# A change to a kernel

A Trainium2 kernel in raw Bass. Each change is traced through the code before it is run; then its result is given, and at the end why.

## The inputs

The reference program's inputs, by name, type and shape:

~~~text
x: float32 [8, 256, 512]
ctx_2048: float32 [8, 256, 512]
L0_ffn_w1: float32 [2048, 512]
L0_ffn_w2: float32 [512, 2048]
~~~

## The kernel

This version passes the check below. Parts that the changes do not touch are left out, as marked.

~~~python
from contextlib import ExitStack
import concourse.bass as bass
from concourse import mybir
P = 128
B, D, T = 8, 256, 512
HEADS, HD = 8, 32
NT = D // P
GH = P // HD
KC = T // P
STEPS = NT * KC
UNITS = 2 * STEPS
F = 2048
TILES = B * NT
FC = F // P
WP = 1024
WPIECES = KC * F // WP
EPS_LN, EPS_Q, EPS_N = 1e-5, 1e-5, 1e-12
ALPHA = 5.0
OPERAND = 2.0 ** 6
LN_SCALE = 2.0 ** 18
ROUND = 1.5 * 2.0 ** 23
TAG = 16384.0
def build(nc, x, ctx, ctx_t, w1_t, w2_t, out):
    f32, bf16, f16, i16 = mybir.dt.float32, mybir.dt.bfloat16, mybir.dt.float16, mybir.dt.int16
    ALU, ACT, AX = mybir.AluOpType, mybir.ActivationFunctionType, mybir.AxisListType
# ... lines 26 to 28 left out
    w1_v = w1_t.rearrange("(c p) (h n) -> c h p n", p=P, n=WP)
    w2_v = w2_t.rearrange("(m c p) n -> m p c n", p=P, c=WP // T)
    out_v = out.rearrange("b (t p) n -> (b t) p n", p=P)
    es = ExitStack()
    with es:
        def sb(name, shape, dt):
            return es.enter_context(nc.sbuf_tensor(name, shape, dt))
        def ps(name, shape, dt):
            return es.enter_context(nc.psum_tensor(name, shape, dt))
        def sem(name):
            return es.enter_context(nc.semaphore(name))
        y_all = sb("y_all", [P, TILES, T], f32)
        mean_all = sb("mean_all", [P, TILES], f32)
        var_all = sb("var_all", [P, TILES], f32)
        rstd_all = sb("rstd_all", [P, TILES], f32)
        rest_all = sb("rest_all", [P, TILES], f32)
        w1q = sb("w1q", [P, KC * F], bf16)
        w2q = sb("w2q", [P, FC * T], bf16)
        ident = sb("ident", [P, P], bf16)
        ones = sb("ones", [P, HD], f32)
# ... lines 49 to 55 stand in the diff
        parts = sb("parts", [P, 4, NT, T], f16)
        stacks = [sb(f"stacks{i}", [P, 2, GH, NT, T], f16) for i in range(2)]
        probs = [sb(f"probs{i}", [P, GH, T], f32) for i in range(2)]
        rden = [sb(f"rden{g}", [P, T], f32) for g in range(NT)]
        dfix = sb("dfix", [P, T], f32)
        onum = sb("onum", [P, T], f32)
        stats = sb("stats", [P, NT, 6], f32)
        mv = sb("mv", [P, NT, 2], f32)
        ve = sb("ve", [P, NT], f32)
        rs0 = sb("rs0", [P, NT], f32)
        rs1 = sb("rs1", [P, NT], f32)
# ... lines 67 to 79 stand in the diff
        hint = t_view[:, 0:F]
        hint_low = hint.bitcast(bf16).rearrange("p (n two) -> p n two", two=2)[:, :, 0]
        h_view = t_view[:, F:2 * F].bitcast(bf16)
        hqt = [h_view[:, i * F:(i + 1) * F].rearrange("p (c r) -> p c r", r=P) for i in range(2)]
        xqt = [probs[i][:, 0, 0:T // 2].bitcast(bf16).rearrange("p (c r) -> p c r", r=P) for i in range(2)]
        zrow = sb("zrow", [P, T], f32)
        zint = sb("zint", [P, T], f32)
        xq = [sb(f"xq{i}", [P, T], bf16) for i in range(2)]
# ... lines 88 to 94 left out
        big = ps("big", [P, 4, T], f32)
        slot = [big[:, 0:2, :], big[:, 2:4, :]]
        acc = ps("acc", [P, 2, T], f32)
        den = ps("den", [P, 2, T], f32)
# ... lines 99 to 105 stand in the diff
        consts_v = sem("consts_v")
# ... lines 107 to 121 stand in the diff
        rden_ready = sem("rden_ready")
        acc_taken = sem("acc_taken")
        rows_ready = sem("rows_ready")
        rest_ready = sem("rest_ready")
        act_own = sem("act_own")
        dve_own = sem("dve_own")
        pool_own = sem("pool_own")
        w_in = [sem(f"w_in{i}") for i in range(4)]
        w_summed = sem("w_summed")
        wsum_ready = sem("wsum_ready")
# ... lines 132 to 139 stand in the diff
        xqt_ready = sem("xqt_ready")
        h_done = sem("h_done")
        gelu_done = sem("gelu_done")
        hint_ready = sem("hint_ready")
        ht_done = sem("ht_done")
        hqt_ready = sem("hqt_ready")
# ... lines 146 to 160 stand in the diff
                body(2 * i + 1, 1, 0)
            body(TILES - 2, 0, 1)
            body(TILES - 1, 1, 2)
        class Own:
            def __init__(self, eng, s, base):
                self.eng, self.s, self.n, self.base = eng, s, 0, base
            def add(self, ins):
                self.n += 1
                ins.then_inc(self.s, 1)
            def wait(self):
                self.eng.wait_ge(self.s, self.base + self.n)
# ... lines 172 to 186 stand in the diff
                sp.dma_start(y_all[:, tiles, :], x_v[:, tiles, :]).then_inc(x_in[n], 16)
            def load_context(b, par):
                sp.dma_start(kin[par][:, :, :], ctx_at(b)).then_inc(ctx_in[par], 16)
            def load_values(b, par):
                sp.dma_start(vin[par][:, :, :], ctx_t_at(b)).then_inc(v_in[par], 16)
            def ctx_at(b):
                return ctx_v[b] if isinstance(b, int) else ctx_v[bass.ds(b, 1)].rearrange("o p t n -> (o p) t n")
            def ctx_t_at(b):
                return ctx_t_v[b] if isinstance(b, int) else ctx_t_v[bass.ds(b, 1)].rearrange("o p c d -> (o p) c d")
            def stack(b, par):
                sp.wait_ge(high_ready, 2 * b + 2)
                sp.wait_ge(low_ready, 2 * b + 2)
# ... lines 199 to 238 stand in the diff
                if isinstance(t, int):
                    sp.dma_start(out_v[t], y_all[:, t, :]).then_inc(stored, 16)
                else:
                    sp.dma_start(out_v[bass.ds(t, 1)].rearrange("o p n -> (o p) n"), tile_of(y_all, t)).then_inc(stored, 16)
            over_tiles(sp, store)
            sp.wait_ge(stored, 16 * TILES)
        @block.gpsimd
        def _(pool):
            nc.gpsimd.memset(ident[:, :], 0.0).then_inc(consts, 1)
            nc.gpsimd.memset(round_col[:, :], ROUND).then_inc(consts, 1)
# ... lines 249 to 311 stand in the diff
            def own_at(base):
                return Own(act, act_own, base)
            def rstd(b, own):
                act.wait_ge(var_ready, b + 1)
# ... lines 316 to 331 stand in the diff
                own.wait()
                nc.scalar.activation(rden[g][:, :], rden[g][:, :], ACT.Exp, scale=-1.0).then_inc(rden_ready, 1)
            def exps(b, step, place):
                act.wait_ge(probs_used, STEPS * b + step + 1)
                for u in range(2):
                    e = 2 * step + u
                    act.wait_ge(scores_ready, UNITS * b + e + 1)
                    nc.scalar.activation(probs[step % 2][:, 2 * u:2 * u + 2, :], slot[place[e]], ACT.Exp,
                                         scale=ALPHA / OPERAND ** 2).then_inc(probs_ready, 1)
            def rows_estimate(n, tiles, own):
                act.wait_ge(rows_ready, tiles.stop)
                own.add(nc.scalar.activation(rest_all[:, tiles], var_all[:, tiles], ACT.Ln))
                own.wait()
                nc.scalar.activation(rest_all[:, tiles], rest_all[:, tiles], ACT.Exp,
# ... lines 346 to 388 stand in the diff
            def take_xt(t, par):
                act.wait_ge(xt_done, t + 1)
                nc.scalar.activation(xqt[par][:, :, :], xt_ps.rearrange("p (c r) -> p c r", r=P),
                                     ACT.Copy).then_inc(xqt_ready, 1)
            def gelu(t, par):
                for n in range(4):
                    act.wait_ge(h_done, 4 * t + n + 1)
                    nc.scalar.activation(gel[par][:, bass.ts(n, T)], big[:, n, :], ACT.Gelu,
                                         scale=cs1[par][:, :]).then_inc(gelu_done, 1)
            def take_ht(t, par):
                for n in range(2):
                    act.wait_ge(ht_done, 2 * t + n + 1)
                    src = ht_ps[:, n * F // 2:(n + 1) * F // 2].bitcast(i16).rearrange("p (c r) -> p c r", r=P)
# ... lines 402 to 412 left out
            over_tiles(act, tile)
        @block.tensor
        def _(pe):
# ... lines 416 to 424 stand in the diff
                for j in range(2):
                    h = 2 * u + j
                    mm = nc.tensor.matmul(where[:, j, :], stacks[par][:, 1, h, g, bass.ts(c, P)],
                                          stacks[par][:, 0, h, g, :], start=True, stop=True)
                mm.then_inc(scores_ready, 1)
            def values(b, par, step):
                g, c = step // KC, step % KC
                pe.wait_ge(probs_ready, UNITS * b + 2 * step + 2)
                if c == 0:
                    if g == 0:
                        pe.wait_ge(v_in[par], 16 + 8 * (b - par))
                    pe.wait_ge(acc_taken, NT * b + g + 1)
                for j in range(GH):
                    h = GH * g + j
                    nc.tensor.matmul(acc[HD * j:HD * j + HD, g, :], vin[par][:, c, HD * h:HD * h + HD],
                                     probs[step % 2][:, j, :], start=(c == 0), stop=(c == KC - 1))
                for j in range(GH):
                    mm = nc.tensor.matmul(den[HD * j:HD * j + HD, g, :], ones[:, :],
                                          probs[step % 2][:, j, :], start=(c == 0), stop=(c == KC - 1))
                mm.then_inc(probs_used, 1)
            sums(0, 1, slot[0])
            sums(0, 0, slot[1])
            pe.wait_ge(sums_taken, 1)
# ... lines 448 to 458 stand in the diff
                    k = place[what[1]]
                    if held[k][0] == "e":
                        pe.wait_ge(probs_ready, UNITS * b + held[k][1] + 1)
                    else:
                        pe.wait_ge(sums_taken, 2 * (b + 2) + {"k": 1, "q": 2}[held[k][1]])
                    held[k] = what
                    return slot[k]
                for s in range(STEPS):
# ... lines 467 to 479 stand in the diff
            def transpose_x(t, par):
                pe.wait_ge(yq_ready, t + 1)
                for c in range(KC):
                    mm = nc.tensor.transpose(xt_ps[:, bass.ts(c, P)], xq[par][:, bass.ts(c, P)], ident[:, :])
                mm.then_inc(xt_done, 1)
            def hidden(t, par, first=False):
                pe.wait_ge(xqt_ready, t + 1)
                for n in range(4):
                    if not first:
                        pe.wait_ge(gelu_done, 4 * t - 4 + n + 1)
                    for c in range(KC):
                        mm = nc.tensor.matmul(big[:, n, :], xqt[par][:, c, :],
                                              w1q[:, c * F + n * T:c * F + (n + 1) * T],
                                              start=(c == 0), stop=(c == KC - 1))
                    mm.then_inc(h_done, 1)
            def transpose_h(t, first=False):
                pe.wait_ge(hint_ready, t + 1)
                for n in range(2):
                    for k in range(8):
                        c = 8 * n + k
                        mm = nc.tensor.transpose(ht_ps[:, bass.ts(c, P)], hint_low[:, bass.ts(c, P)], ident[:, :])
                    mm.then_inc(ht_done, 1)
            def result(t, par):
                for c in range(FC):
                    if c % 8 == 0:
                        pe.wait_ge(hqt_ready, 2 * t + c // 8 + 1)
                    if c == 0:
                        pe.wait_ge(out_ready, t + 1)
                    mm = nc.tensor.matmul(out_ps, hqt[par][:, c, :], w2q[:, bass.ts(c, T)],
                                          start=(c == 0), stop=(c == FC - 1))
                mm.then_inc(out_done, 1)
            pe.wait_ge(acc_taken, 2 + 2 * B)
# ... lines 512 to 519 stand in the diff
                transpose_h(t)
                if left < 1:
                    pe.wait_ge(xqt_ready, t + 2)
                    transpose_x(t + 2, par)
                result(t, par)
            over_tiles(pe, tile)
        @block.vector
# ... lines 527 to 542 stand in the diff
                own.add(last)
                own.wait()
                nc.vector.tensor_scalar(ve[:, :], mv[:, :, 1], EPS_LN, None, ALU.add).then_inc(var_ready, 1)
            def newton_rsqrt(y1, y0, v, own):
                own.add(nc.vector.tensor_tensor(y1, y0, y0, ALU.mult))
                own.wait()
                own.add(nc.vector.scalar_tensor_tensor(out=y1, in0=y1, scalar=-0.5, in1=v, op0=ALU.mult, op1=ALU.mult))
# ... lines 550 to 577 stand in the diff
                nc.vector.tensor_tensor(dfix[:, :], den[:, g, :], rden[g][:, :], ALU.mult)
                nc.vector.tensor_tensor(onum[:, :], acc[:, g, :], rden[g][:, :], ALU.mult).then_inc(acc_taken, 1)
                dve.wait_ge(acc_taken, n + 3)
                own.add(nc.vector.scalar_tensor_tensor(out=dfix[:, :], in0=dfix[:, :], scalar=2.0, in1=onum[:, :],
                                                       op0=ALU.subtract, op1=ALU.mult))
                own.wait()
                y = tile_of(y_all, n)
                own.add(nc.vector.tensor_tensor(y, y, dfix[:, :], ALU.subtract))
                own.wait()
                dve.sem_inc(passed, 1)
                own.add(nc.vector.bn_stats(stats2[:, :], y))
                own.wait()
                dve.sem_inc(passed, 1)
                own.add(nc.vector.bn_aggr(mv2[:, :], stats2[:, :]))
                own.wait()
                nc.vector.tensor_copy(mean_all[:, bass.ds(n, 1)], mv2[:, 0:1])
                nc.vector.tensor_scalar(var_all[:, bass.ds(n, 1)], mv2[:, 1:2], EPS_LN, None,
                                        ALU.add).then_inc(rows_ready, 1)
                dve.wait_ge(rows_ready, n + 1)
# ... lines 597 to 642 stand in the diff
                own.add(nc.vector.tensor_scalar(zrow[:, :], tile_of(y_all, t), mean_all[:, bass.ds(t, 1)],
                                                rstd_all[:, bass.ds(t, 1)], ALU.subtract, ALU.mult))
                own.wait()
                own.add(nc.vector.tensor_reduce(zmax[:, :], zrow[:, :], AX.X, ALU.max, apply_absolute_value=True))
                own.wait()
                own.add(nc.vector.tensor_scalar(zmax[:, :], zmax[:, :], EPS_Q, None, ALU.max))
                own.wait()
                nc.vector.tensor_scalar(cs1[par][:, :], zmax[:, :], wmean[:, 0:1], 1.0 / 127.0, ALU.mult, ALU.mult)
                own.add(nc.vector.reciprocal(zscale[:, :], zmax[:, :]))
                own.wait()
                own.add(nc.vector.tensor_scalar(zscale[:, :], zscale[:, :], 127.0, None, ALU.mult))
                own.wait()
                own.add(nc.vector.tensor_scalar(zint[:, :], zrow[:, :], zscale[:, :], ROUND, ALU.mult, ALU.add))
                own.wait()
                nc.vector.tensor_scalar(xq[par][:, :], zint[:, :], -ROUND, None, ALU.add).then_inc(yq_ready, 1)
                dve.wait_ge(yq_ready, t + 1)
            def quantise_hidden(t, par, own, first=False):
                for n in range(2):
                    dve.wait_ge(gelu_done, 4 * t + 2 * n + 2)
                    last = nc.vector.tensor_reduce(hmaxp[:, n:n + 1], gel[par][:, bass.ts(n, F // 2)], AX.X, ALU.max,
                                                   apply_absolute_value=True)
                own.add(last)
                own.wait()
                own.add(nc.vector.tensor_scalar(hmax[:, :], hmaxp[:, 0:1], hmaxp[:, 1:2], EPS_Q, ALU.max, ALU.max))
                own.wait()
                nc.vector.tensor_scalar(cs2[par][:, :], hmax[:, :], wmean[:, 1:2], 1.0 / 127.0, ALU.mult, ALU.mult)
                own.add(nc.vector.reciprocal(hsc[:, :], hmax[:, :]))
                own.wait()
                own.add(nc.vector.tensor_scalar(hsc[:, :], hsc[:, :], 127.0, None, ALU.mult))
                own.wait()
                if not first:
                    dve.wait_ge(ht_done, 2 * t)
                nc.vector.tensor_scalar(hint, gel[par], hsc[:, :], ROUND + TAG, ALU.mult, ALU.add).then_inc(hint_ready, 1)
# ... lines 676 to 681 left out
            def tile(t, par, left):
# ... lines 683 to 690 left out
                nc.vector.scalar_tensor_tensor(out=y, in0=out_ps, scalar=cs2[par][:, :], in1=y,
                                               op0=ALU.mult, op1=ALU.add).then_inc(out_ready, 1)
# ... lines 693 to 710 left out
~~~

## The check

Each version is built for the chip and then run in the instruction-level simulator with its race detector on. The run must end, and the outputs must be finite and agree with the reference within bounds. A version can fail by a data race, a semaphore race, a deadlock, NaN or inf, wrong values, a read of memory that it has not written, or a refusal by the build. The simulator fills memory that was never written with NaN and refuses most reads of bytes that still belong to an earlier tile. The race detector takes semaphore waits and drains, with what follows from them, as order. Queue order serves between TensorE's matmuls and transposes, except in the row-tile case below; on another engine it does not order a compute instruction's write after an earlier compute instruction's read, whatever the distance. It also counts as data races, when nothing orders them, two engines on one PSUM bank and 32-partition quadrant, reads included; two matmuls from different row tiles of one tiling mode into one bank and quadrant; and two Pool instructions in which different Q7 cores both read or both write the same 16 partitions, the cores being counted from each operand's start partition. A wait on an engine's compute instruction covers its earlier compute instructions. Most reads of SBUF or PSUM bytes last written under another tensor's name are refused, padding included.

## Change 1, to the kernel above

~~~diff
--- before.py
+++ after.py
@@ -49,7 +49,7 @@
         head_sum = sb("head_sum", [P, P], f32)
         kin = [sb(f"kin{i}", [P, NT, T], f32) for i in range(2)]
         vin = [sb(f"vin{i}", [P, KC, D], f32) for i in range(2)]
-        xn = sb("xn", [P, NT, T], f32)
+        xn = [sb(f"xn{i}", [P, NT, T], f32) for i in range(2)]
         sq = [sb(f"sq{s}", [P, NT, T], f32) for s in range(2)]
         msum = [sb(f"msum{s}", [P, NT, T], f32) for s in range(2)]
         rn = [sb(f"rn{s}", [P, NT, T], f32) for s in range(2)]
@@ -67,13 +67,14 @@
         stats2 = sb("stats2", [P, 6], f32)
         mv2 = sb("mv2", [P, 2], f32)
         wraw = sb("wraw", [P, 4, WP], f32)
-        wint = sb("wint", [P, WP], f32)
         round_col = sb("round_col", [P, 1], f32)
-        wabs = sb("wabs", [P, 2, WPIECES], f32)
+        wabs = sb("wabs", [P, 2, 2], f32)
+        wabs_all = sb("wabs_all", [P, 2, 2], f32)
         wsum = sb("wsum", [P, 2], f32)
         wtot = sb("wtot", [P, 2], f32)
         wmean = sb("wmean", [P, 2], f32)
         wscale = sb("wscale", [P, 2], f32)
+        first_squares = [probs[s][:, 0:NT, :] for s in range(2)]
         g_view = stacks[0][:, :, :, :, :].rearrange("p s h t n -> p (s h t n)").bitcast(f32)
         gel = [g_view[:, 0:F], g_view[:, F:2 * F]]
         t_view = stacks[1][:, :, :, :, :].rearrange("p s h t n -> p (s h t n)").bitcast(f32)
@@ -99,7 +100,7 @@
         xt_ps = acc[:, 0, 0:T // 2].bitcast(bf16)
         out_ps = acc[:, 1, :]
         ht_ps = den[:, :, :].rearrange("p a n -> p (a n)").bitcast(bf16)
-        x_in = [sem(f"x_in{i}") for i in range(3)]
+        x_in = [sem(f"x_in{i}") for i in range(4)]
         ctx_in = [sem(f"ctx_in{i}") for i in range(2)]
         v_in = [sem(f"v_in{i}") for i in range(2)]
         consts = sem("consts")
@@ -107,15 +108,15 @@
         var_ready = sem("var_ready")
         rstd_ready = sem("rstd_ready")
         xn_ready = sem("xn_ready")
-        squares_ready = sem("squares_ready")
+        squares_ready = [sem(f"squares_ready{s}") for s in range(2)]
         sums_ready = sem("sums_ready")
         sums_taken = sem("sums_taken")
         rnorm_ready = sem("rnorm_ready")
-        rsq_ready = sem("rsq_ready")
+        vy2_ready = [sem(f"vy2_ready{s}") for s in range(2)]
         unit_ready = sem("unit_ready")
         high_ready = sem("high_ready")
         low_ready = sem("low_ready")
-        stacked = sem("stacked")
+        stacked = [sem(f"stacked{u}") for u in range(2)]
         scores_ready = sem("scores_ready")
         probs_ready = sem("probs_ready")
         probs_used = sem("probs_used")
@@ -132,8 +133,8 @@
         wtot_ready = sem("wtot_ready")
         wmean_ready = sem("wmean_ready")
         wscale_ready = sem("wscale_ready")
-        w_read = sem("w_read")
-        w_ready = sem("w_ready")
+        w_ready_v = sem("w_ready_v")
+        w_ready_p = sem("w_ready_p")
         passed = sem("passed")
         yq_ready = sem("yq_ready")
         xt_done = sem("xt_done")
@@ -146,15 +147,22 @@
         out_done = sem("out_done")
         out_ready = sem("out_ready")
         stored = sem("stored")
-        PREPARE, NEXT, LAST = range(3)
-        PAIRS = (B - 2) // 2
+        LOOPED = B - 4
+        LOOP = 0
         FPAIRS = (TILES - 2) // 2
+        assert LOOPED == KC
         def over_batches(eng, body):
-            with eng.Fori(0, PAIRS) as i:
-                body(2 * i, 0, PREPARE, i)
-                body(2 * i + 1, 1, PREPARE, i)
-            body(B - 2, 0, NEXT, PAIRS)
-            body(B - 1, 1, LAST, PAIRS)
+            with eng.Fori(0, LOOPED // 2) as i:
+                body(2 * i, 0, LOOP)
+                body(2 * i + 1, 1, LOOP)
+            for b in range(LOOPED, B):
+                body(b, b % 2, b)
+        def prepares(kind):
+            return kind + 2 < B
+        def begins(kind):
+            return kind + 3 < B
+        def has_next(kind):
+            return kind + 1 < B
         def over_tiles(eng, body):
             with eng.Fori(0, FPAIRS) as i:
                 body(2 * i, 0, 0)
@@ -172,15 +180,17 @@
         def tile_of(buf, n):
             return buf[:, n, :] if isinstance(n, int) else buf[:, bass.ds(n, 1), :].rearrange("p o n -> p (o n)")
         block = es.enter_context(nc.Block())
-        K_STEP, Q_STEP = 1, 4
+        K_STEP, Q_STEP = 0, 2
         def slots(kind):
             order = []
             for step in range(STEPS):
-                if step < STEPS - 1 or kind != LAST:
+                if step < STEPS - 1 or has_next(kind):
                     order += [2 * step + 2, 2 * step + 3]
-                if kind == PREPARE and step in (K_STEP, Q_STEP):
+                if prepares(kind) and step in (K_STEP, Q_STEP):
                     order.append("k" if step == K_STEP else "q")
             return {0: 0, 1: 1} | {what: n % 2 for n, what in enumerate(order)}
+        def buffer_of(j):
+            return j % 4, j // WPIECES, j % WPIECES
         @block.sync
         def _(sp):
             def load_x(n, tiles):
@@ -199,40 +209,54 @@
                 for h in range(GH):
                     for quad, (qs, ks) in enumerate(((0, 2), (1, 2), (0, 3), (1, 3))):
                         sp.dma_start(stacks[par][HD * quad:HD * quad + HD, :, h, :, :],
-                                     parts[HD * h:HD * h + HD, qs:ks + 1:ks - qs, :, :]).then_inc(stacked, 16)
-            def load_piece(buf, m, b, half, pair):
+                                     parts[HD * h:HD * h + HD, qs:ks + 1:ks - qs, :, :]).then_inc(stacked[h // 2], 16)
+            def load_piece(buf, m, n, half):
                 dst = wraw[:, buf, :]
                 if m == 0:
-                    src = w1_v[pair, half] if isinstance(pair, int) else \
-                        w1_v[bass.ds(pair, 1), half].rearrange("o p n -> (o p) n")
+                    src = w1_v[n, half] if isinstance(n, int) else \
+                        w1_v[bass.ds(n, 1), half].rearrange("o p n -> (o p) n")
                     sp.dma_start(dst, src).then_inc(w_in[buf], 16)
                 else:
-                    src = w2_v[b] if isinstance(b, int) else w2_v[bass.ds(b, 1)].rearrange("o p c n -> (o p) c n")
+                    src = w2_v[n] if isinstance(n, int) else w2_v[bass.ds(n, 1)].rearrange("o p c n -> (o p) c n")
                     sp.dma_start(dst.rearrange("p (c n) -> p c n", n=T), src).then_inc(w_in[buf], 16)
+            def load_second(j):
+                buf, m, n = buffer_of(j)
+                load_piece(buf, m, n if m else n // 2, n % 2)
+            load_x(0, slice(0, NT))
             load_context(0, 0)
-            load_x(0, slice(0, NT))
+            load_x(1, slice(NT, 2 * NT))
             load_context(1, 1)
-            load_x(1, slice(NT, 2 * NT))
             load_values(0, 0)
-            load_x(2, slice(2 * NT, TILES))
-            for j in range(2 * WPIECES):
-                if j == 4:
-                    stack(0, 0)
-                if j >= 4:
-                    sp.wait_ge(w_summed, j - 3)
-                load_piece(j % 4, j % 2, j // 2, j // 2 % 2, j // 4)
-            sp.wait_ge(w_summed, 2 * WPIECES)
-            def body(b, par, kind, pair):
-                if kind == PREPARE:
-                    sp.wait_ge(unit_ready, 2 * b + 2)
-                    load_context(b + 2, par)
-                if kind != LAST:
+            load_x(2, slice(2 * NT, 3 * NT))
+            load_x(3, slice(3 * NT, TILES))
+            stack(0, 0)
+            sp.wait_ge(unit_ready, 1)
+            load_context(2, 0)
+            def body(b, par, kind):
+                if begins(kind):
+                    sp.wait_ge(unit_ready, 2 * b + 3)
+                    load_context(b + 3, 1 - par)
+                if kind == LOOP:
+                    sp.wait_ge(w_summed, 2 * b + 1)
+                    for m in range(2):
+                        for half in range(2):
+                            load_piece(2 * m + half, m, 2 * b + half if m else b, half)
+                if has_next(kind):
+                    sp.wait_ge(scores_ready, UNITS * b + 2)
+                    stack(b + 1, 1 - par)
                     sp.wait_ge(probs_used, 2 + STEPS * b)
                     load_values(b + 1, 1 - par)
-                    stack(b + 1, 1 - par)
-                sp.wait_ge(w_read, 2 * b + 2)
-                for m in range(2):
-                    load_piece(2 * par + m, m, b, par, pair)
+                if kind == B - 3:
+                    sp.wait_ge(w_summed, 1 + 2 * LOOPED)
+                    for j in range(4):
+                        load_second(j)
+                if kind == B - 2:
+                    for j in range(4, 2 * WPIECES):
+                        if j % 4 == 3:
+                            sp.wait_ge(w_ready_p, j // 4)
+                        else:
+                            sp.wait_ge(w_ready_v, 3 * (j // 4 - 1) + j % 4 + 1)
+                        load_second(j)
             over_batches(sp, body)
             def store(t, par, _):
                 sp.wait_ge(out_ready, t + 2)
@@ -249,63 +273,72 @@
             pool.wait_ge(consts, 1)
             nc.gpsimd.affine_select(out=ident[:, :], in_=ident[:, :], compare_op=ALU.not_equal, fill=1.0,
                                     base=0, pattern=[[-1, P]], channel_multiplier=1).then_inc(consts, 1)
-            def squares(b, s, src):
-                nc.gpsimd.tensor_tensor(sq[s][:, :, :], src[:, :, :], src[:, :, :],
-                                        ALU.mult).then_inc(squares_ready, 1)
-            def squares_k(b, par):
+            def squares(b, s, src, dst):
+                nc.gpsimd.tensor_tensor(dst, src[:, :, :], src[:, :, :], ALU.mult).then_inc(squares_ready[s], 1)
+            def squares_k(b, par, dst):
                 pool.wait_ge(ctx_in[par], 8 * (b - par) + 16)
-                squares(b, 1, kin[par])
-            def squares_q(b):
+                squares(b, 1, kin[par], dst)
+            def squares_q(b, par, dst):
                 pool.wait_ge(xn_ready, b + 1)
-                squares(b, 0, xn)
-            def rsq(b, s):
+                squares(b, 0, xn[par], dst)
+            def vy2(b, s, own):
                 pool.wait_ge(rnorm_ready, 2 * b + (2 - s))
-                nc.gpsimd.tensor_tensor(sq[s][:, :, :], rn[s][:, :, :], rn[s][:, :, :],
-                                        ALU.mult).then_inc(rsq_ready, 1)
+                own.add(nc.gpsimd.tensor_tensor(sq[s][:, :, :], rn[s][:, :, :], rn[s][:, :, :], ALU.mult))
+                own.wait()
+                nc.gpsimd.tensor_tensor(sq[s][:, :, :], sq[s][:, :, :], msum[s][:, :, :],
+                                        ALU.mult).then_inc(vy2_ready[s], 1)
             def low(b, s):
                 pool.wait_ge(high_ready, 2 * b + (2 - s))
                 nc.gpsimd.tensor_tensor(parts[:, 2 * s + 1, :, :], rn[s][:, :, :], parts[:, 2 * s, :, :],
                                         ALU.subtract).then_inc(low_ready, 1)
-            def weights(b, par, m, dst):
-                pool.wait_ge(w_in[2 * par + m], 8 * (b - par) + 16 * 5)
-                pool.sem_inc(passed, 1)
-                nc.gpsimd.tensor_scalar(wint[:, :], wraw[:, 2 * par + m, :], wscale[:, m:m + 1], ROUND,
-                                        ALU.mult, ALU.add).then_inc(w_read, 1)
-                pool.wait_ge(w_read, 4 + 2 * b + m + 1)
-                pool.sem_inc(passed, 1)
-                nc.gpsimd.tensor_scalar(wint[:, :], wint[:, :], ROUND + 1.0, ROUND - 1.0,
-                                        ALU.min, ALU.max).then_inc(pool_own, 1)
-                pool.wait_ge(pool_own, 2 * b + m + 1)
-                nc.gpsimd.tensor_tensor(dst[:, bass.ds(WP * b, WP)], wint[:, :],
-                                        round_col[:, :].to_broadcast([P, WP]), ALU.subtract).then_inc(w_ready, 1)
-                pool.wait_ge(w_ready, 2 * b + m + 1)
-            squares_k(0, 0)
-            squares_q(0)
-            rsq(0, 1)
-            rsq(0, 0)
+            def ternary(j, own):
+                buf, m, n = buffer_of(j)
+                piece = wraw[:, buf, :]
+                pool.wait_ge(w_in[buf], 16 * (LOOPED + j // 4 + 1))
+                own.add(nc.gpsimd.tensor_scalar(piece, piece, wscale[:, m:m + 1], ROUND, ALU.mult, ALU.add))
+                own.wait()
+                own.add(nc.gpsimd.tensor_scalar(piece, piece, ROUND + 1.0, ROUND - 1.0, ALU.min, ALU.max))
+                own.wait()
+                nc.gpsimd.tensor_tensor((w1q, w2q)[m][:, bass.ts(n, WP)], piece,
+                                        round_col[:, :].to_broadcast([P, WP]), ALU.subtract).then_inc(w_ready_p, 1)
+            own = Own(pool, pool_own, 0)
+            squares_k(0, 0, sq[1][:, :, :])
+            squares_k(1, 1, first_squares[1])
+            squares_q(1, 1, first_squares[0])
+            vy2(0, 1, own)
             low(0, 1)
             low(0, 0)
-            squares_k(1, 1)
-            squares_q(1)
-            rsq(1, 1)
-            rsq(1, 0)
+            vy2(1, 1, own)
+            pool.wait_ge(unit_ready, 3)
+            squares_k(2, 0, sq[1][:, :, :])
             low(1, 1)
             low(1, 0)
-            pool.wait_ge(wsum_ready, 1)
-            nc.gpsimd.partition_all_reduce(wtot[:, :], wsum[:, :], P, bass.bass_isa.ReduceOp.add).then_inc(wtot_ready, 1)
-            pool.wait_ge(wscale_ready, 1)
-            def body(b, par, kind, _):
-                if kind == PREPARE:
-                    squares_k(b + 2, par)
-                    squares_q(b + 2)
-                weights(b, par, 0, w1q)
-                if kind == PREPARE:
-                    rsq(b + 2, 1)
-                weights(b, par, 1, w2q)
-                if kind == PREPARE:
-                    rsq(b + 2, 0)
+            squares_q(2, 0, sq[0][:, :, :])
+            N_FIRST, N_BATCH = own.n, 2
+            peeled = Own(pool, pool_own, N_FIRST + N_BATCH * LOOPED)
+            def body(b, par, kind):
+                own = Own(pool, pool_own, N_FIRST + N_BATCH * b) if kind == LOOP else peeled
+                if prepares(kind):
+                    vy2(b + 2, 1, own)
+                    vy2(b + 2, 0, own)
                     low(b + 2, 1)
+                    if begins(kind):
+                        squares_k(b + 3, 1 - par, sq[1][:, :, :])
                     low(b + 2, 0)
+                    if begins(kind):
+                        squares_q(b + 3, 1 - par, sq[0][:, :, :])
+                if kind == LOOP:
+                    assert own.n == N_BATCH
+                if kind == LOOPED:
+                    pool.wait_ge(wsum_ready, 1)
+                    nc.gpsimd.partition_all_reduce(wtot[:, :], wsum[:, :], P,
+                                                   bass.bass_isa.ReduceOp.add).then_inc(wtot_ready, 1)
+                if kind == B - 2:
+                    pool.wait_ge(wscale_ready, 1)
+                if kind >= B - 2:
+                    for j in range(WPIECES * (kind - (B - 2)), WPIECES * (kind - (B - 2) + 1)):
+                        if buffer_of(j)[0] == 3:
+                            ternary(j, own)
             over_batches(pool, body)
         @block.scalar
         def _(act):
@@ -316,16 +349,14 @@
                 own.add(nc.scalar.activation(rs0[:, :], ve[:, :], ACT.Ln))
                 own.wait()
                 nc.scalar.activation(rs0[:, :], rs0[:, :], ACT.Exp, scale=-0.5).then_inc(rstd_ready, 1)
-            def norm_estimate(b, s, own):
+            def norm_log(b, s, own):
+                if not isinstance(b, int) or b > 0:
+                    act.wait_ge(low_ready, 2 * (b - 1) + (2 - s))
                 act.wait_ge(sums_taken, 2 * b + (2 - s))
                 own.add(nc.scalar.activation(rn[s][:, :, :], msum[s][:, :, :], ACT.Ln, scale=LN_SCALE))
+            def norm_estimate(s, own):
                 own.wait()
                 nc.scalar.activation(rn[s][:, :, :], rn[s][:, :, :], ACT.Exp, scale=-0.5).then_inc(rnorm_ready, 1)
-            def high(b, s):
-                act.wait_ge(unit_ready, 2 * b + (2 - s))
-                if not isinstance(b, int) or b > 0:
-                    act.wait_ge(stacked, 256 * b)
-                nc.scalar.activation(parts[:, 2 * s, :, :], rn[s][:, :, :], ACT.Copy).then_inc(high_ready, 1)
             def group_tail(b, g, own):
                 act.wait_ge(probs_used, 2 + STEPS * b + KC * (g + 1))
                 own.add(nc.scalar.activation(rden[g][:, :], den[:, g, :], ACT.Ln))
@@ -346,43 +377,47 @@
                                      scale=-0.5).then_inc(rest_ready, 1)
             nc.scalar.preload_act_table_set("natural_log_exp_and_others")
             own = Own(act, act_own, 0)
-            for b in range(2):
-                rstd(b, own)
-                norm_estimate(b, 1, own)
-                norm_estimate(b, 0, own)
-                high(b, 1)
-                high(b, 0)
+            rstd(0, own)
+            norm_log(0, 1, own)
+            norm_estimate(1, own)
+            rstd(1, own)
+            norm_log(0, 0, own)
+            norm_estimate(0, own)
+            rstd(2, own)
+            for s in (1, 0):
+                norm_log(1, s, own)
+                norm_estimate(s, own)
             for step in range(2):
-                exps(0, step, slots(PREPARE))
-            N_FIRST = own.n
-            N_TAILS, N_BATCH = 2, 2 + 3
-            def body(b, par, kind, _):
-                own = Own(act, act_own, N_FIRST + (N_BATCH * b if kind == PREPARE else
-                                                   N_BATCH * (B - 2) + N_TAILS * (b - (B - 2))))
+                exps(0, step, slots(LOOP))
+            N_FIRST, N_BATCH = own.n, 2 + 2 + 1
+            peeled = Own(act, act_own, N_FIRST + N_BATCH * LOOPED)
+            def body(b, par, kind):
+                own = Own(act, act_own, N_FIRST + N_BATCH * b) if kind == LOOP else peeled
                 place = slots(kind)
                 for step in range(2, STEPS):
-                    if kind == PREPARE:
-                        if step == 2:
-                            rstd(b + 2, own)
+                    if prepares(kind):
                         if step == K_STEP + 2:
-                            norm_estimate(b + 2, 1, own)
+                            norm_log(b + 2, 1, own)
+                        if step == K_STEP + 3:
+                            norm_estimate(1, own)
                         if step == Q_STEP + 2:
-                            norm_estimate(b + 2, 0, own)
-                        if step == 7:
-                            high(b + 2, 1)
-                    if step == 5:
+                            norm_log(b + 2, 0, own)
+                        if step == Q_STEP + 3:
+                            norm_estimate(0, own)
+                    if step == 6:
                         group_tail(b, 0, own)
+                    if step == 7 and begins(kind):
+                        rstd(b + 3, own)
                     exps(b, step, place)
-                if kind != LAST:
+                if has_next(kind):
                     exps(b + 1, 0, place)
                 group_tail(b, 1, own)
-                if kind != LAST:
+                if has_next(kind):
                     exps(b + 1, 1, place)
-                if kind == PREPARE:
-                    high(b + 2, 0)
-                assert own.n == (N_BATCH if kind == PREPARE else N_TAILS)
+                if kind == LOOP:
+                    assert own.n == N_BATCH
             over_batches(act, body)
-            own = Own(act, act_own, N_FIRST + N_BATCH * (B - 2) + 2 * N_TAILS)
+            own = peeled
             rows_estimate(0, slice(0, TILES - 2), own)
             rows_estimate(1, slice(TILES - 2, TILES), own)
             nc.scalar.preload_act_table_set("gelu_and_others")
@@ -416,9 +451,10 @@
             pe.wait_ge(consts, 3)
             pe.wait_ge(consts_v, 1)
             def sums(b, s, where):
-                pe.wait_ge(squares_ready, 2 * b + (2 - s))
+                pe.wait_ge(squares_ready[s], b + 1)
+                src = first_squares[s] if isinstance(b, int) and b == 1 else sq[s]
                 for t in range(NT):
-                    mm = nc.tensor.matmul(where[:, t, :], head_sum[:, :], sq[s][:, t, :], start=True, stop=True)
+                    mm = nc.tensor.matmul(where[:, t, :], head_sum[:, :], src[:, t, :], start=True, stop=True)
                 mm.then_inc(sums_ready, 1)
             def scores(par, step, u, where):
                 g, c = step // KC, step % KC
@@ -448,11 +484,11 @@
             sums(1, 1, slot[0])
             pe.wait_ge(sums_taken, 2)
             sums(1, 0, slot[1])
-            pe.wait_ge(stacked, 256)
             for u in range(2):
+                pe.wait_ge(stacked[u], 128)
                 pe.wait_ge(sums_taken, u + 3)
                 scores(0, 0, u, slot[u])
-            def body(b, par, kind, _):
+            def body(b, par, kind):
                 held = {0: ("e", 0), 1: ("e", 1)}
                 place = slots(kind)
                 def next_slot(what):
@@ -467,13 +503,13 @@
                     if s < STEPS - 1:
                         for u in range(2):
                             scores(par, s + 1, u, next_slot(("e", 2 * s + 2 + u)))
-                    elif kind != LAST:
-                        pe.wait_ge(stacked, 256 * (b + 2))
+                    elif has_next(kind):
                         for u in range(2):
+                            pe.wait_ge(stacked[u], 128 * (b + 2))
                             scores(1 - par, 0, u, next_slot(("e", UNITS + u)))
-                    if kind == PREPARE and s == K_STEP:
+                    if prepares(kind) and s == K_STEP:
                         sums(b + 2, 1, next_slot(("s", "k")))
-                    if kind == PREPARE and s == Q_STEP:
+                    if prepares(kind) and s == Q_STEP:
                         sums(b + 2, 0, next_slot(("s", "q")))
                     values(b, par, s)
             over_batches(pe, body)
@@ -512,8 +548,11 @@
             transpose_x(0, 0)
             pe.wait_ge(xqt_ready, 1)
             transpose_x(1, 1)
-            pe.wait_ge(w_ready, 2 * WPIECES)
+            pe.wait_ge(w_ready_v, 6)
+            pe.wait_ge(w_ready_p, 2)
             hidden(0, 0, True)
+            pe.wait_ge(w_ready_v, 12)
+            pe.wait_ge(w_ready_p, 4)
             def tile(t, par, left):
                 if left < 2:
                     hidden(t + 1, 1 - par)
@@ -527,16 +566,16 @@
         def _(dve):
             nc.vector.memset(head_sum[:, :], 0.0).then_inc(dve_own, 1)
             dve.wait_ge(dve_own, 1)
-            for h, (free, n) in enumerate(((probs_used, 2), (acc_taken, 2), (out_ready, 1), (w_read, 4))):
+            for h, (free, n) in enumerate(((probs_used, 2), (acc_taken, 2), (out_ready, 1), (w_summed, 1))):
                 nc.vector.memset(head_sum[HD * h:HD * h + HD, HD * h:HD * h + HD], 1.0).then_inc(free, n)
             nc.vector.memset(ones[:, :], 1.0).then_inc(consts_v, 1)
-            def row_stats(b, own, arrived=2):
-                dve.wait_ge(x_in[arrived], 16)
-                dve.sem_inc(passed, 1)
+            nc.vector.memset(wabs_all[:, :, :], 0.0).then_inc(dve_own, 1)
+            def row_stats(b, own):
                 for t in range(NT):
                     last = nc.vector.bn_stats(stats[:, t, :], tile_of(y_all, NT * b + t))
                 own.add(last)
                 own.wait()
+                dve.wait_ge(xn_ready, b) if not isinstance(b, int) or b > 0 else None
                 dve.sem_inc(passed, 1)
                 for t in range(NT):
                     last = nc.vector.bn_aggr(mv[:, t, :], stats[:, t, :])
@@ -550,28 +589,54 @@
                 own.wait()
                 own.add(nc.vector.scalar_tensor_tensor(out=y1, in0=y1, scalar=1.5, in1=y0, op0=ALU.add, op1=ALU.mult))
                 own.wait()
-            def layer_norm(b, own):
+            def row_rsqrt(b, own):
                 dve.wait_ge(rstd_ready, b + 1)
                 newton_rsqrt(rs1[:, :], rs0[:, :], ve[:, :], own)
-                if not isinstance(b, int) or b > 0:
-                    dve.wait_ge(unit_ready, 2 * b)
+            def layer_norm(b, par):
                 for t in range(NT):
-                    last = nc.vector.tensor_scalar(xn[:, t, :], tile_of(y_all, NT * b + t), mv[:, t, 0:1],
+                    last = nc.vector.tensor_scalar(xn[par][:, t, :], tile_of(y_all, NT * b + t), mv[:, t, 0:1],
                                                    rs1[:, t:t + 1], ALU.subtract, ALU.mult)
                 last.then_inc(xn_ready, 1)
             def clip_sums(b, s, where):
                 dve.wait_ge(sums_ready, 2 * b + (2 - s))
                 nc.vector.tensor_scalar(msum[s][:, :, :], where, EPS_N ** 2, None, ALU.max).then_inc(sums_taken, 1)
             def unit(b, s, src, own):
-                dve.wait_ge(rsq_ready, 2 * b + (2 - s))
-                own.add(nc.vector.scalar_tensor_tensor(out=sq[s][:, :, :], in0=sq[s][:, :, :], scalar=-0.5 * LN_SCALE,
-                                                       in1=msum[s][:, :, :], op0=ALU.mult, op1=ALU.mult))
-                own.wait()
-                own.add(nc.vector.scalar_tensor_tensor(out=rn[s][:, :, :], in0=sq[s][:, :, :], scalar=1.5,
-                                                       in1=rn[s][:, :, :], op0=ALU.add, op1=ALU.mult))
-                own.wait()
-                nc.vector.scalar_tensor_tensor(out=rn[s][:, :, :], in0=rn[s][:, :, :], scalar=OPERAND * LN_SCALE ** 0.5,
+                dve.wait_ge(vy2_ready[s], b + 1)
+                own.add(nc.vector.scalar_tensor_tensor(out=rn[s][:, :, :], in0=sq[s][:, :, :], scalar=3.0 / LN_SCALE,
+                                                       in1=rn[s][:, :, :], op0=ALU.subtract, op1=ALU.mult))
+                own.wait()
+                nc.vector.scalar_tensor_tensor(out=rn[s][:, :, :], in0=rn[s][:, :, :],
+                                               scalar=-0.5 * OPERAND * LN_SCALE ** 1.5,
                                                in1=src[:, :, :], op0=ALU.mult, op1=ALU.mult).then_inc(unit_ready, 1)
+                dve.wait_ge(unit_ready, 2 * b + (2 - s))
+            def high(b, s):
+                if not isinstance(b, int) or b > 0:
+                    for u in range(2):
+                        dve.wait_ge(stacked[u], 128 * b)
+                nc.vector.tensor_copy(parts[:, 2 * s, :, :], rn[s][:, :, :]).then_inc(high_ready, 1)
+            def sum_weights(b, m, own):
+                for half in range(2):
+                    dve.wait_ge(w_in[2 * m + half], 16 * (b + 1))
+                nc.vector.tensor_reduce(wabs[:, m, :], wraw[:, 2 * m:2 * m + 2, :], AX.X, ALU.add,
+                                        apply_absolute_value=True).then_inc(w_summed, 1)
+                dve.wait_ge(w_summed, 2 * b + m + 2)
+                own.add(nc.vector.tensor_tensor(wabs_all[:, m, :], wabs_all[:, m, :], wabs[:, m, :], ALU.add))
+            def weight_scales():
+                nc.vector.tensor_scalar(wmean[:, :], wtot[:, :], 1.0 / (F * T), EPS_Q, ALU.mult,
+                                        ALU.max).then_inc(wmean_ready, 1)
+                dve.wait_ge(wmean_ready, 1)
+                nc.vector.reciprocal(wscale[:, :], wmean[:, :]).then_inc(wscale_ready, 1)
+                dve.wait_ge(wscale_ready, 1)
+            def ternary(j, own):
+                buf, m, n = buffer_of(j)
+                piece = wraw[:, buf, :]
+                dve.wait_ge(w_in[buf], 16 * (LOOPED + j // 4 + 1))
+                own.add(nc.vector.tensor_scalar(piece, piece, wscale[:, m:m + 1], ROUND, ALU.mult, ALU.add))
+                own.wait()
+                own.add(nc.vector.tensor_scalar(piece, piece, ROUND + 1.0, ROUND - 1.0, ALU.min, ALU.max))
+                own.wait()
+                nc.vector.tensor_scalar((w1q, w2q)[m][:, bass.ts(n, WP)], piece, ROUND, None,
+                                        ALU.subtract).then_inc(w_ready_v, 1)
             def group_end(b, g, own):
                 n = NT * b + g
                 dve.wait_ge(rden_ready, n + 1)
@@ -597,46 +662,87 @@
             def rows_rsqrt(n, tiles, own):
                 dve.wait_ge(rest_ready, n + 1)
                 newton_rsqrt(rstd_all[:, tiles], rest_all[:, tiles], var_all[:, tiles], own)
-            N_PREPARE = 2 + 3 + 2 * 2
-            N_END = 4
-            N_BATCH = N_PREPARE + 2 * N_END
-            own = Own(dve, dve_own, 1)
-            for b in range(2):
-                row_stats(b, own, b)
-                layer_norm(b, own)
-                clip_sums(b, 1, slot[0])
-                clip_sums(b, 0, slot[1])
-                unit(b, 1, kin[b], own)
-                unit(b, 0, xn, own)
-            assert own.n == 2 * N_PREPARE
-            for j in range(2 * WPIECES):
-                dve.wait_ge(w_in[j % 4], 16 * (j // 4 + 1))
-                nc.vector.tensor_reduce(wabs[:, j % 2, j // 2:j // 2 + 1], wraw[:, j % 4, :], AX.X, ALU.add,
-                                        apply_absolute_value=True).then_inc(w_summed, 1)
-            dve.wait_ge(w_summed, 2 * WPIECES)
-            nc.vector.tensor_reduce(wsum[:, :], wabs[:, :, :], AX.X, ALU.add).then_inc(wsum_ready, 1)
-            dve.wait_ge(wtot_ready, 1)
-            nc.vector.tensor_scalar(wmean[:, :], wtot[:, :], 1.0 / (F * T), EPS_Q, ALU.mult,
-                                    ALU.max).then_inc(wmean_ready, 1)
-            dve.wait_ge(wmean_ready, 1)
-            nc.vector.reciprocal(wscale[:, :], wmean[:, :]).then_inc(wscale_ready, 1)
-            def body(b, par, kind, _):
-                own = Own(dve, dve_own, 1 + 2 * N_PREPARE + (N_BATCH * b if kind == PREPARE else
-                                                             N_BATCH * (B - 2) + 2 * N_END * (b - (B - 2))))
+            own = Own(dve, dve_own, 2)
+            dve.wait_ge(x_in[0], 16)
+            row_stats(0, own)
+            row_rsqrt(0, own)
+            layer_norm(0, 0)
+            dve.wait_ge(xn_ready, 1)
+            nc.vector.tensor_tensor(sq[0][:, :, :], xn[0][:, :, :], xn[0][:, :, :],
+                                    ALU.mult).then_inc(squares_ready[0], 1)
+            dve.wait_ge(x_in[1], 16)
+            row_stats(1, own)
+            clip_sums(0, 1, slot[0])
+            row_rsqrt(1, own)
+            layer_norm(1, 1)
+            clip_sums(0, 0, slot[1])
+            def vy2_q(b):
+                dve.wait_ge(rnorm_ready, 2 * b + 2)
+                own.add(nc.vector.tensor_tensor(sq[0][:, :, :], rn[0][:, :, :], rn[0][:, :, :], ALU.mult))
+                own.wait()
+                nc.vector.tensor_tensor(sq[0][:, :, :], sq[0][:, :, :], msum[0][:, :, :],
+                                        ALU.mult).then_inc(vy2_ready[0], 1)
+            vy2_q(0)
+            unit(0, 1, kin[0], own)
+            high(0, 1)
+            unit(0, 0, xn[0], own)
+            high(0, 0)
+            clip_sums(1, 1, slot[0])
+            clip_sums(1, 0, slot[1])
+            dve.wait_ge(x_in[2], 16)
+            row_stats(2, own)
+            row_rsqrt(2, own)
+            layer_norm(2, 0)
+            vy2_q(1)
+            unit(1, 1, kin[1], own)
+            unit(1, 0, xn[1], own)
+            high(1, 1)
+            high(1, 0)
+            clip_sums(2, 1, slot[slots(LOOP)["k"]])
+            N_FIRST = 2 + own.n
+            N_BATCH = 2 + 2 + (2 + 3) + 2 * 4
+            peeled = Own(dve, dve_own, N_FIRST + N_BATCH * LOOPED)
+            def body(b, par, kind):
+                own = Own(dve, dve_own, N_FIRST + N_BATCH * b) if kind == LOOP else peeled
                 place = slots(kind)
-                if kind == PREPARE:
-                    row_stats(b + 2, own)
-                    layer_norm(b + 2, own)
-                    clip_sums(b + 2, 1, slot[place["k"]])
+                if prepares(kind):
+                    clip_sums(b + 2, 0, slot[place["q"]])
+                if begins(kind):
+                    dve.wait_ge(x_in[3], 16)
+                    dve.sem_inc(passed, 1)
+                    row_stats(b + 3, own)
+                if prepares(kind):
                     unit(b + 2, 1, kin[par], own)
-                    clip_sums(b + 2, 0, slot[place["q"]])
+                    high(b + 2, 1)
+                if kind == LOOP:
+                    for m in range(2):
+                        sum_weights(b, m, own)
+                if kind == LOOPED:
+                    own.wait()
+                    nc.vector.tensor_reduce(wsum[:, :], wabs_all[:, :, :], AX.X, ALU.add).then_inc(wsum_ready, 1)
+                if kind == LOOPED + 1:
+                    dve.wait_ge(wtot_ready, 1)
+                    weight_scales()
+                second = [j for j in range(WPIECES * (kind - (B - 2)), WPIECES * (kind - (B - 2) + 1))
+                          if buffer_of(j)[0] < 3] if kind >= B - 2 else []
+                for j in second[:3]:
+                    ternary(j, own)
                 group_end(b, 0, own)
-                if kind == PREPARE:
-                    unit(b + 2, 0, xn, own)
+                if begins(kind):
+                    row_rsqrt(b + 3, own)
+                if prepares(kind):
+                    unit(b + 2, 0, xn[par], own)
+                    high(b + 2, 0)
+                if begins(kind):
+                    layer_norm(b + 3, 1 - par)
+                    clip_sums(b + 3, 1, slot[slots(max(kind, 0))["k"]])
+                for j in second[3:]:
+                    ternary(j, own)
                 group_end(b, 1, own)
-                assert own.n == (N_BATCH if kind == PREPARE else 2 * N_END)
+                if kind == LOOP:
+                    assert own.n == N_BATCH, own.n
             over_batches(dve, body)
-            done = 1 + 2 * N_PREPARE + N_BATCH * (B - 2) + 4 * N_END
+            done = peeled.base + peeled.n
             own = Own(dve, dve_own, done)
             rows_rsqrt(0, slice(0, TILES - 2), own)
             def quantise_rows(t, par, own):
~~~

### Trace

1. Hunks in order.
   - `xn` becomes two buffers. `wint` goes and `wabs` shrinks. `wabs_all` and the alias `first_squares` (in `probs`) are new.
   - `x_in` grows to four. `squares_ready`, `vy2_ready` (for `rsq_ready`) and `stacked` become pairs. `w_read`/`w_ready` become `w_ready_v`/`w_ready_p`.
   - Four batches are looped and four peeled. The k/q steps become 0 and 2, and `buffer_of` is new.
   - Sync: new load order, weights read twice (batches 0..3, then a second pass).
   - Pool: `vy2`, squares one batch earlier, `ternary` for buffer 3, late all-reduce.
   - Scalar: `high` leaves, `norm_log` is split off, `rstd(b+3)`.
   - Tensor: `sums` source, `stacked[u]`, new weight waits.
   - Vector: row statistics ahead, `high`, `sum_weights`, `ternary`, new counts.

2. Space: `xn` adds 4096 bytes and `wint` frees 4096. `wabs` goes from 64 to 16 bytes and `wabs_all` adds 16. Growth is nil. Semaphores grow by four going by the visible list.

3. Slots with K=0, Q=2: e2:0, e3:1, k:0, e4:1, e5:0, e6:1, e7:0, q:1, e8:0. With 18 entries, e16:0 and e17:1; without k/q there are 16 entries and the same end. This matches `held = {0: ("e", 0), 1: ("e", 1)}`. e5 waits `sums_taken` 2(b+2)+1, e9 waits +2. At b=0 these are 5 (preamble `clip_sums(2, 1, ...)`) and 6 (first line of the body). `slots(max(kind,0))["k"]` for kinds 0..4 is 0, as in the next batch.

4. Preamble, does it lock? Vector: stats(0), newton after `rstd_ready` 1, xn[0], square, stats(1), `clip_sums(0,1)`. Scalar's `norm_log(0,1)` waits `sums_taken` 1, then does `rstd(1)`, which Vector's `row_rsqrt(1)` needs; the clip was issued before it. `rstd(2)` needs `var_ready` 3, from `row_stats(2)`, which follows `unit(0,*)`, `high(0,*)` and `clip_sums(1,*)`. Those need `rnorm_ready` 2 (already given), Pool's `vy2(0,1)` (after `xn_ready` 2) and PE's `sums(1,*)`. Then `norm_log(1,1)` wants `low_ready` 1, given after `high(0,1)`. `high(1,1)` wants both `stacked` at 128: `stack(0,0)` needs high/low 2 only. Pool's `squares_k(2,0)` needs `unit_ready` 3 and `ctx_in[0]` 32; Sync loads that after `unit_ready` 1. Nothing circular.

5. Vector's last preamble line waits `sums_ready` 5, from PE body 0, s=0. PE needs e0..e2 exponentials: `exps(0,0)` and `exps(0,1)` stand in Scalar's preamble with `probs_used` 2 already given. It closes.

6. Steady state: `clip_sums(b+3,1)` stands before `group_end(b,1)`. Does PE's `sums(b+3,1)` need `group_end(b,1)`? It runs in body b+1 at s=0, before `values(b+1,0)`. Its slot needs e2 of b+1, so `exps(b+1,1)`, behind `group_tail(b,1)`, which needs only the values of b. Values step 4 of b needs `acc_taken` 2b+2, i.e. `group_end(b-1,1)`, earlier on Vector. Squares: Pool's `squares_k(b+3)` follows `low(b+2,1)`, fed by `high(b+2,1)` early in body b. No cycle.

7. Scalar in body b: step 2 `norm_log` k, step 3 estimate, step 4 q, step 5 estimate, step 6 tail, step 7 `rstd(b+3)`. q's clip waits for PE s=2, whose slot needs e6, made by `exps(b,3)`, ahead of step 4. `rstd(b+3)` needs `row_stats(b+3)`, which precedes Vector's waits for tail or rstd. Fine.

8. Overwrites. sq[1]: `squares_k(b+3)` follows `low(b+2,1)`, whose `high_ready` follows `unit(b+2,1)`. sq[0] likewise after `low(b+2,0)`. msum[s]: clips follow the preceding `unit`, which waited `vy2_ready[s]`, so after Pool's read; `rnorm_ready` covers Scalar's. rn[s]: `norm_log` waits `low_ready` of b-1, covering Vector's high copy through `high_ready`. xn[1-par]: its reader `unit(b+1,0)` ends with a wait on `unit_ready`; Pool's square was earlier. mv: `row_stats` waits `xn_ready` b before `bn_aggr`. ve and rs0: newton's own waits precede the next `var_ready`. parts: `high` waits both `stacked` at 128b, and `low` follows `high_ready`.

9. `first_squares`: Pool writes probs[1], probs[0]; PE reads them as batch 1's squares. `exps(0,0)` overwrites probs[0] after `scores_ready` 1, which lies after both sums on PE. The tensor name is the same. `sums(b+2,...)` never has b+2==1.

10. Two engines on one semaphore: `squares_ready[0]` gets Vector's increment, then Pool's. Pool's waits `xn_ready` 2, later on Vector than the square, and a wait covers earlier instructions. `vy2_ready[0]`: Vector gives 1 and 2; Pool's third needs `rnorm_ready` 6, downstream of `low(1,0)`. Ordered.

11. `stacked[u]`: two heads × four quads × 16 = 128. The Trainium skill's DMA page warns that two DMAs in flight on one semaphore can meet a partial count; each wait here is for the full sum. Batch b+1's stacking cannot start before `high(b+1)`, which waited for all of batch b. Closed. `scores_ready` 16b+2 frees stacks[1-par].

12. Context: `load_context(b+3, 1-par)` waits `unit_ready` 2b+3 = `unit(b+1,1)`, last reader of that buffer. Pool expects 32 for batch 3, 48 for batch 4; this agrees.

13. Counts. Vector: stats 2, newton 3, unit 2, weights 2, ends 8 = 17; `N_BATCH` = 2+2+5+8 = 17. Base 2 covers both `dve_own` memsets. Scalar: 2+2+1 = 5. Pool: 2, one per `vy2`. Peeled bases follow.

14. First weight pass: batches 0..3 load w1_v[b, half] and w2_v[2b+half], all eight of each. Sync waits `w_summed` 2b+1; with the initial 1, b=1 needs 3. Vector waits `w_in` 16(b+1). `wabs[:, m, :]` is read by the add; the next write comes after many own waits. `wabs_all` was zeroed and covered. `wsum` follows own.wait.

15. Second pass: kind 5 waits `w_summed` 9, loads j=0..3. `ternary` waits 80, then 96, 112, 128, as 64 came earlier. Sync j=4 waits v 1, j=7 p 1, j=8 v 4, j=11 p 2, j=12 v 7, j=15 p 3. Vector handles 0,1,2,4,5,6 in kind 6 and 8,9,10,12,13,14 in kind 7; Pool 3,7 and 11,15. Every wait is met by an earlier piece of the same buffer. `bass.ts(n, WP)` matches c*F+half*WP and two T chunks. PE waits 6/2 for w1, 12/4 for w2.

16. Scales are ready: wtot in kind 4, `weight_scales` in kind 5, `wscale_ready` before Pool's first ternary. Operands stay SBUF on Pool.

17. Algebra: (rn²·m − 3/L)·rn·(−0.5·O·L^1.5) = (1.5 − 0.5·L·m·rn²)·rn·O·√L, the former Newton step. Sizes: rn² at most about 4e18, finite.

18. Do the omitted `passed` increments matter? Nothing printed waits on `passed`; `row_stats` in the loop keeps them. The left-out tile lines may use `done`, which is still defined as base plus n.

19. Weighing: no fault met. The riskiest access is Scalar's `rn[s]` rewrite against two other readers, closed by `act.wait_ge(low_ready, 2 * (b - 1) + (2 - s))`; the riskiest order is `clip_sums(b+3,1)` ahead of `group_end(b,1)`, closed in step 6. The forecast is a pass.

Verdict before the run: it passes the check (chance of passing: 86 in 100).

### Result

The version passed the check.

## Why change 1 passed

A near version failed with a data race:

~~~text
RaceCondition: Single-core race (core 0)
WRITE(rn1) without proper synchronization with prior op READ(rn1) which is Pool instruction #19, but this WRITE is only synchronized with Pool instructions through #18.
Prior Instruction I-402 :  PL TensorTensor wait:S[high_ready]>=3 out=[dt.float16@parts_set+3072:[[4096, 128], [1, 1024]]] in=[dt.float32@rn1_set:[[1024, 128], [1, 1024]], dt.float16@parts_set+2048:[[4096, 128], [1, 1024]]] op=AluOpType.subtract  update:S[low_ready]++1
[cut]
~~~

From that version to this one:

~~~diff
--- before.py
+++ after.py
@@ -351,4 +351,6 @@
                 nc.scalar.activation(rs0[:, :], rs0[:, :], ACT.Exp, scale=-0.5).then_inc(rstd_ready, 1)
             def norm_log(b, s, own):
+                if not isinstance(b, int) or b > 0:
+                    act.wait_ge(low_ready, 2 * (b - 1) + (2 - s))
                 act.wait_ge(sums_taken, 2 * b + (2 - s))
                 own.add(nc.scalar.activation(rn[s][:, :, :], msum[s][:, :, :], ACT.Ln, scale=LN_SCALE))
@@ -384,5 +386,4 @@
             rstd(2, own)
             for s in (1, 0):
-                act.wait_ge(low_ready, 2 - s)
                 norm_log(1, s, own)
                 norm_estimate(s, own)
~~~

The easiest break is the reuse of `rn[1]` between batches. Pool's `low(b, s)` reads `rn[s]`, and Scalar's `norm_log` rewrites it for the next batch. `low_ready` is the sign that the read is over.

In the near version only batch 1 had a wait, `act.wait_ge(low_ready, 2 - s)`, so in `body` `norm_log(b + 2, ...)` had only `sums_taken`. The message names the read: `wait:S[high_ready]>=3`, a subtract from `rn1` into `parts`, which is `low(1, 1)`. The writer is not printed; likely it is `norm_log(2, 1)` in the first loop trip. Its `sums_taken` 5 comes from `clip_sums(2, 1, ...)`, whose sums need `squares_k(2, 0, ...)`. Pool issues that just before `low(1, 1)`, which fits "only synchronized with Pool instructions through #18" against #19.

The passing version waits inside `norm_log` for `2 * (b - 1) + (2 - s)`. That is 3 for batch 2, key side, exactly the increment of `low(1, 1)`; for batch 1 it equals the old `2 - s`. The rule comes from the stated check and the message: a wait orders only what precedes the instruction awaited.

On a chip. No chip run of this version is shown, and a pass in the simulator leaves that open.

The trace in hindsight. The forecast was right. Step 8 decided it: "norm_log waits low_ready of b-1", the line the near version lacked in the loop; step 19 ranked it as the riskiest access. Recounted: `sums_taken` 5 and 6 in step 3, Vector's 2+2+5+8 = 17 and Scalar's 5 in step 13, `w_summed` 9 and the ternary waits 80 to 128 in steps 14 and 15 all agree with the code. The pass settles step 6's doubt about `clip_sums(b+3,1)` ahead of `group_end(b,1)`, and the joint increments of step 10, for the checker. Step 18 touched left-out tile lines but rested on none.

To carry over. When squares or sums for a later batch are issued ahead of the last read of a reused buffer, check that the next writer's waits cover that read in the loop as well as in the preamble; the sums' arrival no longer implies it.
